# A change to a kernel

A Trainium2 kernel in Tile. Each change is traced through the code before it is run; then its result is given, and at the end why.

## The inputs

From the reference program:

~~~python
kernel_name = 'mk_adj_resnorm_d4_adj_256_8a2271'
~~~

The reference program's inputs, by name, type and shape:

~~~text
x: float32 [128, 64, 256]
adj: float32 [128, 64, 64]
nodemask: float32 [128, 64]
L0_gnn_W1: float32 [5, 256, 512]
L0_gnn_b1: float32 [5, 512]
L0_gnn_W2: float32 [5, 512, 256]
L0_gnn_b2: float32 [5, 256]
L0_gnn_fusion_w: float32 [5]
L1_gnn_W: float32 [256, 256]
L1_gnn_b: float32 [256]
L2_gnn_W: float32 [256, 256]
L2_gnn_conv_w: float32 [4]
L2_gnn_conv_b: float32 [1]
L3_gnn_weight: float32 [5, 256, 256]
L3_gnn_w_ih: float32 [768, 256]
L3_gnn_w_hh: float32 [768, 256]
L3_gnn_b_ih: float32 [768]
L3_gnn_b_hh: float32 [768]
~~~

## The kernel

This version passes the check below. Lines that stand in the diff are not repeated here, as marked.

~~~python
from contextlib import ExitStack
import numpy as np
import concourse.bass as bass
import concourse.tile as tile
from concourse import mybir
from concourse._compat import with_exitstack
F32 = mybir.dt.float32
AF = mybir.ActivationFunctionType
ALU = mybir.AluOpType
AX = mybir.AxisListType
PSUM = bass.MemoryType.PSUM
B, N, D, HID, L = 128, 64, 256, 512, 5
NG, NJ = 5, 25
GROUPS = [
    list(range(25)),
    [0, 1, 2, 3, 4, 5, 6, 7, 8],
    [0, 9, 10, 11, 12, 13, 14],
    [6, 7, 8, 12, 13, 14],
    [3, 4, 5, 9, 10, 11],
]
CB = 8
NCH = B // CB
NP = CB // 2
SB = 16
NS = B // SB
RUNS = [[(0, 25)], [(0, 9)], [(0, 1), (9, 6)], [(6, 3), (12, 3)], [(3, 3), (9, 3)]]
TILES = [(0, 4 * i, 4) for i in range(4)] + [(1, 8 * i, 8) for i in range(2)] + [(g, 0, SB) for g in (2, 3, 4)]
NT = len(TILES)
TROWS = [n * len(GROUPS[g]) for g, _, n in TILES]
TR = max(TROWS)
TOFF = [sum(TROWS[:t]) for t in range(NT)]
NC0 = sum(TROWS)
EPS_LN = 1e-5
@with_exitstack
def gnn_stack(
    ctx: ExitStack,
    tc: tile.TileContext,
    x: bass.AP,
    adj: bass.AP,
    maskT: bass.AP,
    w1: bass.AP,
    b1T: bass.AP,
    w2: bass.AP,
    b2: bass.AP,
    fusion_w: bass.AP,
    l1w: bass.AP,
    l1b: bass.AP,
    l2wT: bass.AP,
    conv_w: bass.AP,
    conv_b: bass.AP,
    wlT: bass.AP,
    wihT: bass.AP,
    whhT: bass.AP,
    bihT: bass.AP,
    bhhT: bass.AP,
    c_ident: bass.AP,
    c_pair: bass.AP,
    c_block0: bass.AP,
    c_eye0: bass.AP,
    out: bass.AP,
# ... lines 61 to 172 stand in the diff
        s = small.tile([p, n], F32, name=name + "s")
        nc.vector.tensor_add(s, v, z)
        r = small.tile([p, n], F32, name=name + "r")
        nc.gpsimd.tensor_tensor(r, s, mhalf[:p, :n], ALU.pow)
        o = small.tile([p, n], F32, name=name + "o")
        nc.vector.scalar_tensor_tensor(o, v, 0.0, r, op0=ALU.not_equal, op1=ALU.mult)
        return o
    def layernorm(y):
        st = small.tile([128, NP, 6], F32, name="st")
        mv = small.tile([128, NP, 2], F32, name="mv")
        for p in range(NP):
            nc.vector.bn_stats(st[:, p, :], y[:, p, :])
            nc.vector.bn_aggr(mv[:, p, :], st[:, p, :])
        ve = small.tile([128, NP], F32, name="ve")
        nc.vector.tensor_scalar(ve, mv[:, :, 1], EPS_LN, None, op0=ALU.add)
        rs = small.tile([128, NP], F32, name="rs")
        nc.gpsimd.tensor_tensor(rs, ve, mhalf[:, :NP], ALU.pow)
        for p in range(NP):
# ... lines 191 to 198 stand in the diff
                nc.tensor.matmul(
                    p[:, q * 128 : (q + 1) * 128], src[:, q, k * 128 : (k + 1) * 128], m[:, q, :], start=True, stop=True
                )
# ... lines 202 to 328 stand in the diff
        rdeg = small.tile([128, NP], F32, name="rdeg")
        nc.vector.tensor_scalar(rdeg, rsum, 1.0, None, op0=ALU.add)
        rinv = small.tile([128, NP], F32, name="rinv")
        nc.vector.tensor_scalar(rinv, rsum, 1e-9, None, op0=ALU.add)
        nc.vector.reciprocal(rinv, rinv)
        dinv1 = inv_sqrt(rdeg, NP, 128, "d1")
        A1 = work.tile([128, NP, 128], F32, name="A1", bufs=1)
        nc.vector.tensor_add(A1, Ab, ident[:, None, :].to_broadcast([128, NP, 128]))
        nc.vector.tensor_mul(A1, A1, dinv1[:, :, None].to_broadcast([128, NP, 128]))
        nc.vector.tensor_mul(Ab, Ab, rinv[:, :, None].to_broadcast([128, NP, 128]))
        yield
        AT1 = work.tile([128, NP, 128], F32, name="AT1", bufs=1)
        p = psum("pT1").rearrange("p (q n) -> p q n", q=NP)
        for q in range(NP):
            nc.tensor.transpose(p[:, q, :], A1[:, q, :], ident)
        nc.vector.tensor_mul(AT1, p, dinv1[:, :, None].to_broadcast([128, NP, 128]))
        poly = work.tile([128, NP, 128], F32, tag="poly", name="poly3", bufs=2)
        p = psum("pT2").rearrange("p (q n) -> p q n", q=NP)
        for q in range(NP):
            nc.tensor.transpose(p[:, q, :], Ab[:, q, :], ident)
        nc.vector.scalar_tensor_tensor(
            poly, p, cw[:, 3:4], cI[:, 2, None, :].to_broadcast([128, NP, 128]), op0=ALU.mult, op1=ALU.add
        )
        yield
        ag = gather(xt, AT1, "ag1")
        for k in (1, 0):
            p = psum("pp").rearrange("p (q n) -> p q n", q=NP)
            for q in range(NP):
                nc.tensor.matmul(p[:, q, :], Ab[:, q, :], poly[:, q, :], start=True, stop=True)
            poly = work.tile([128, NP, 128], F32, tag="poly", name=f"poly{k}", bufs=2)
            nc.vector.tensor_add(poly, p, cI[:, k, None, :].to_broadcast([128, NP, 128]))
        yield
        for u in range(NP // 2):
            p = psum("pd").rearrange("p (q d) -> p q d", q=2)
            for h in range(2):
                q = 2 * u + h
                for k in range(2):
                    nc.tensor.matmul(
                        p[:, h, :], ag[:, k, q * 128 : (q + 1) * 128], L1W[:, k, :], start=k == 0, stop=k == 1
                    )
            nc.vector.tensor_add(xt[:, 2 * u : 2 * u + 2, :], p, xt[:, 2 * u : 2 * u + 2, :])
        nc.vector.tensor_add(xt, xt, l1bs[:, None, :].to_broadcast([128, NP, D]))
        layernorm(xt)
        yield
        ag = gather(xt, poly, "ag2")
        yield
        for u in range(NP // 2):
            p = psum("pd").rearrange("p (q d) -> p q d", q=2)
            for h in range(2):
                q = 2 * u + h
                for k in range(2):
                    nc.tensor.matmul(
                        p[:, h, :], ag[:, k, q * 128 : (q + 1) * 128], L2W[:, k, :], start=k == 0, stop=k == 1
                    )
            v = work.tile([128, 2, D], F32, name="v", bufs=1)
            nc.scalar.activation(v, p, AF.Identity, bias=cb)
            nc.vector.scalar_tensor_tensor(v, v, 0.2, v, op0=ALU.mult, op1=ALU.max)
            nc.vector.tensor_add(xt[:, 2 * u : 2 * u + 2, :], v, xt[:, 2 * u : 2 * u + 2, :])
        layernorm(xt)
        state[c] = (xt, A01)
# ... lines 389 to 405 stand in the diff
                )
                for p, q, last in ((pn, 4 + j, True), (pr, j, False), (pz, 2 + j, False)):
                    for k in range(2):
# ... lines 409 to 444 stand in the diff
                    nc.tensor.transpose(p[:, q * 128 : (q + 1) * 128], hT[:, k, q * 128 : (q + 1) * 128], ident)
                pv = p.rearrange("p (q f) -> p q f", q=NP)
                f = slice(k * 128, (k + 1) * 128)
                if l < L - 1:
                    nc.scalar.copy(h[:, :, f], pv)
                else:
                    for q in range(NP):
                        nc.vector.scalar_tensor_tensor(
# ... lines 453 to 491 stand in the diff
    pair = np.repeat((b128[:, None] == np.arange(2)[None]).astype(np.float32), N, axis=1).reshape(128, 2, N)
    block = np.zeros((TR, 4, TR), np.float32)
    eye = np.zeros((TR, NT, NJ), np.float32)
    for t, (g, _, nb) in enumerate(TILES):
        graph = np.concatenate([np.repeat(np.arange(nb), n) for _, n in RUNS[g]])
        local = np.concatenate(
            [sum(m for _, m in RUNS[g][:i]) + np.tile(np.arange(n), nb) for i, (_, n) in enumerate(RUNS[g])]
        )
        r = TROWS[t]
        block[:r, min(g, 3), :r] = graph[:, None] == graph[None]
        eye[np.arange(r), t, local] = 1.0
    return {"ident": ident, "pair": pair, "block0": block, "eye0": eye}
def kernel(**inputs):
    import concourse.bacc as _bacc
    from concourse.bass_utils import run_bass_kernel_spmd as _run
    def columns(v, n):
        return np.asarray(v).reshape(n, 128).T
    given = {
        "x": inputs["x"],
        "adj": inputs["adj"],
        "maskT": columns(inputs["nodemask"], B // 2),
        "w1": inputs["L0_gnn_W1"],
        "b1T": columns(inputs["L0_gnn_b1"], NG * 4),
        "w2": inputs["L0_gnn_W2"],
        "b2": inputs["L0_gnn_b2"],
        "fusion_w": inputs["L0_gnn_fusion_w"],
        "l1w": inputs["L1_gnn_W"],
        "l1b": inputs["L1_gnn_b"],
        "l2wT": np.asarray(inputs["L2_gnn_W"]).T,
        "conv_w": inputs["L2_gnn_conv_w"],
        "conv_b": inputs["L2_gnn_conv_b"],
        "wlT": np.asarray(inputs["L3_gnn_weight"]).transpose(0, 2, 1),
        "wihT": np.asarray(inputs["L3_gnn_w_ih"]).T,
        "whhT": np.asarray(inputs["L3_gnn_w_hh"]).T,
        "bihT": columns(inputs["L3_gnn_b_ih"], 6),
        "bhhT": columns(inputs["L3_gnn_b_hh"], 6),
    }
    given.update({f"c_{k}": v for k, v in _constants().items()})
    nc = _bacc.Bacc("TRN2", target_bir_lowering=False, num_devices=1)
    arrays, args = {}, {}
    for name, v in given.items():
        a = np.ascontiguousarray(v)
        arrays[f"in_{name}_dram"] = a
        args[name] = nc.dram_tensor(f"in_{name}_dram", a.shape, mybir.dt.from_np(a.dtype), kind="ExternalInput").ap()
    args["out"] = nc.dram_tensor("out_0_dram", (B, N, D), F32, kind="ExternalOutput").ap()
    with tile.TileContext(nc) as tc:
        gnn_stack(tc, **args)
    r = _run(nc, [arrays], core_ids=[0])
    return r.results[0]["out_0_dram"]
~~~

## The check

Each version is built for the chip and then run in the instruction-level simulator with its race detector on. The run must end, and the outputs must be finite and agree with the reference within bounds. A version can fail by a data race, a semaphore race, a deadlock, NaN or inf, wrong values, a read of memory that it has not written, or a refusal by the build. The simulator fills memory that was never written with NaN and refuses most reads of bytes that still belong to an earlier tile. Tile gives a tile its slot at its first write; tiles of one tag take their slots in the order in which the code first writes them, while other ready work may be reordered; a deadlock over slots is found when the kernel is built.

## Change 1, to the kernel above

~~~diff
--- before.py
+++ after.py
@@ -61,112 +61,14 @@
 ):
     nc = tc.nc
     wp = ctx.enter_context(tc.tile_pool(name="wp", bufs=1))
-    work = ctx.enter_context(tc.tile_pool(name="work", bufs=1))
     small = ctx.enter_context(tc.tile_pool(name="small", bufs=2))
-    pg = ctx.enter_context(tc.tile_pool(name="pg", bufs=4, space=PSUM))
-    pt = ctx.enter_context(tc.tile_pool(name="pt", bufs=4, space=PSUM))
-    def const(src, shape, name, eng=None):
-        t = wp.tile(shape, F32, name=name)
+    dram = ctx.enter_context(tc.tile_pool(name="dram", bufs=1, space=bass.MemoryType.DRAM))
+    def const(src, shape, name, eng=None, pool=wp):
+        t = pool.tile(shape, F32, name=name)
         (eng or nc.sync).dma_start(t, src)
         return t
-    def spread(src, n, name, p=128):
-        return const(bass.AP(tensor=src.tensor, offset=src.offset, ap=[[0, p], [1, n]]), [p, n], name)
-    def psum(name):
-        return pt.tile([128, 512], F32, tag="pt", name=name)
-    xv = x.rearrange("(c p two) n d -> c (two n) p d", p=NP, two=2)
-    av = adj.rearrange("(c p two) n m -> c (two n) p m", p=NP, two=2)
-    ov = out.rearrange("(c p two) n d -> c (two n) p d", p=NP, two=2)
-    def load(c):
-        a64 = work.tile([128, NP, N], F32, name="a64", bufs=2)
-        nc.sync.dma_start(a64, av[c])
-        xt = work.tile([128, NP, D], F32, name="xt", bufs=3)
-        nc.sync.dma_start(xt, xv[c])
-        return a64, xt
-    a0 = [wp.tile([TR, NT, NJ], F32, name=f"a0_{i}") for i in range(2)]
-    for t in a0:
-        nc.vector.memset(t, 0.0)
-    A0 = wp.tile([TR, NT, TR], F32, name="A0")
-    nc.gpsimd.memset(A0, 0.0)
-    def load0(s):
-        xg = work.tile([TR, NT, D], F32, name="xg", bufs=1)
-        for t, (g, b0, nb) in enumerate(TILES):
-            b = slice(s * SB + b0, s * SB + b0 + nb)
-            row = 0
-            for f, n in RUNS[g]:
-                rows = slice(row, row + nb * n)
-                row += nb * n
-                col = 0
-                for fc, m in RUNS[g]:
-                    nc.sync.dma_start(a0[s % 2][rows, t, col : col + m], adj[b, f : f + n, fc : fc + m])
-                    col += m
-                nc.sync.dma_start(xg[rows, t, :], x[b, f : f + n, :])
-        return a0[s % 2], xg
-    loaded0 = {0: load0(0)}
-    loaded = {0: load(0), 1: load(1)}
-    ident = const(c_ident, [128, 128], "ident", nc.scalar)
-    pair = const(c_pair, [128, 2, N], "pair", nc.scalar)
-    eye0 = const(c_eye0, [TR, NT, NJ], "eye0", nc.scalar)
-    block0 = const(c_block0, [TR, 4, TR], "block0", nc.scalar)
-    b1 = const(b1T, [128, NG * 4], "b1", nc.scalar)
-    W1 = wp.tile([128, NG, 2, HID], F32, name="W1")
-    W2 = wp.tile([128, NG, 4, D], F32, name="W2")
-    for g in range(NG):
-        nc.scalar.dma_start(W1[:, g], w1[g].rearrange("(k p) e -> p k e", p=128))
-        nc.gpsimd.dma_start(W2[:, g], w2[g].rearrange("(k p) e -> p k e", p=128))
-    b2 = const(b2.rearrange("g (k p) -> p (g k)", p=128), [128, NG * 2], "b2")
-    fw = spread(fusion_w, NG, "fw")
-    cw = spread(conv_w, 4, "cw")
-    cb = spread(conv_b, 1, "cb")
-    l1bs = spread(l1b, D, "l1bs")
-    L1W = const(l1w.rearrange("(k p) e -> p k e", p=128), [128, 2, D], "L1W")
-    L2W = const(l2wT.rearrange("(k p) e -> p k e", p=128), [128, 2, D], "L2W")
-    WHH = const(whhT.rearrange("(k p) e -> p k e", p=128), [128, 2, 3 * D], "WHH", nc.gpsimd)
-    bih = const(bihT, [128, 6], "bih")
-    bhh = const(bhhT, [128, 6], "bhh")
-    mask = const(maskT, [128, B // 2], "mask")
-    mhalf = wp.tile([128, NT], F32, name="mhalf")
-    nc.vector.memset(mhalf, -0.5)
-    brz = wp.tile([128, 4], F32, name="brz")
-    nc.vector.tensor_add(brz, bih[:, 0:4], bhh[:, 0:4])
-    fm = small.tile([128, 1], F32, name="fm")
-    nc.vector.tensor_reduce(fm, fw, AX.X, ALU.max, negate=True)
-    fe = small.tile([128, NG], F32, name="fe")
-    nc.scalar.activation(fe, fw, AF.Exp, bias=fm)
-    fs = small.tile([128, 1], F32, name="fs")
-    nc.vector.reduce_sum(fs, fe, axis=AX.X)
-    fr = small.tile([128, 1], F32, name="fr")
-    nc.vector.reciprocal(fr, fs)
-    gw = wp.tile([128, NG], F32, name="gw")
-    nc.vector.tensor_scalar(gw, fe, fr, None, op0=ALU.mult)
-    gb2 = wp.tile([128, NG, 2], F32, name="gb2")
-    nc.vector.tensor_mul(gb2, b2.rearrange("p (g k) -> p g k", k=2), gw[:, :, None].to_broadcast([128, NG, 2]))
-    fusedT = wp.tile([128, 2, SB, N], F32, name="fusedT")
-    nc.gpsimd.memset(fusedT, 0.0)
-    cI = wp.tile([128, 3, 128], F32, name="cI")
-    for k in range(3):
-        nc.vector.tensor_scalar(cI[:, k, :], ident, cw[:, k : k + 1], None, op0=ALU.mult)
-    V = wp.tile([128, L, 2, 3 * D], F32, name="V")
-    def fold():
-        ih, wl = [], []
-        for q in range(3):
-            t = work.tile([128, 2, D], F32, tag="ew", name=f"ih{q}", bufs=7)
-            nc.gpsimd.dma_start(t, wihT[:, q * D : (q + 1) * D].rearrange("(k p) e -> p k e", p=128))
-            ih.append(t)
-        for l in range(L):
-            t = work.tile([128, 2, D], F32, tag="ew", name=f"wl{l}", bufs=7)
-            nc.gpsimd.dma_start(t, wlT[l].rearrange("(k p) e -> p k e", p=128))
-            wl.append(t)
-        yield
-        for l in range(L):
-            for j in range(2):
-                for q in range(3):
-                    p = psum("pf")
-                    for k in range(2):
-                        nc.tensor.matmul(
-                            p[:, :D], wl[l][:, k, j * 128 : (j + 1) * 128], ih[q][:, k, :], start=k == 0, stop=k == 1
-                        )
-                    nc.vector.tensor_copy(V[:, l, j, q * D : (q + 1) * D], p[:, :D])
-            yield
+    def spread(src, n, name, pool=wp):
+        return const(bass.AP(tensor=src.tensor, offset=src.offset, ap=[[0, 128], [1, n]]), [128, n], name, pool=pool)
     def inv_sqrt(v, n, p, name):
         z = small.tile([p, n], F32, name=name + "z")
         nc.vector.tensor_scalar(z, v, 0.0, None, op0=ALU.is_equal)
@@ -191,8 +93,268 @@
             nc.vector.tensor_scalar(
                 y[:, p, :], y[:, p, :], mv[:, p, 0:1], rs[:, p : p + 1], op0=ALU.subtract, op1=ALU.mult
             )
-    def gather(src, m, name):
-        a = work.tile([128, 2, NP * 128], F32, tag="ag", name=name, bufs=1)
+    def interleave(*gens):
+        gens = list(gens)
+        while gens:
+            for g in list(gens):
+                try:
+                    next(g)
+                except StopIteration:
+                    gens.remove(g)
+    xv = x.rearrange("(c p two) n d -> c (two n) p d", p=NP, two=2)
+    av = adj.rearrange("(c p two) n m -> c (two n) p m", p=NP, two=2)
+    ov = out.rearrange("(c p two) n d -> c (two n) p d", p=NP, two=2)
+    mhalf = wp.tile([128, NT], F32, name="mhalf")
+    nc.vector.memset(mhalf, -0.5)
+    x1 = [dram.tile([128, NP, D], F32, name=f"x1_{c}") for c in range(NCH)]
+    with ExitStack() as c0:
+        w0 = c0.enter_context(tc.tile_pool(name="w0", bufs=1))
+        work = c0.enter_context(tc.tile_pool(name="work0", bufs=1))
+        pt = c0.enter_context(tc.tile_pool(name="pt0", bufs=8, space=PSUM))
+        def psum(name):
+            return pt.tile([128, 512], F32, tag="pt", name=name)
+        a0 = [w0.tile([TR, NT, NJ], F32, name=f"a0_{i}") for i in range(2)]
+        for t in a0:
+            nc.vector.memset(t, 0.0)
+        A0 = w0.tile([TR, NT, TR], F32, name="A0")
+        nc.gpsimd.memset(A0, 0.0)
+        def load0(s):
+            xg = work.tile([TR, NT, D], F32, name="xg", bufs=2)
+            for t, (g, b0, nb) in enumerate(TILES):
+                b = slice(s * SB + b0, s * SB + b0 + nb)
+                row = 0
+                for f, n in RUNS[g]:
+                    rows = slice(row, row + nb * n)
+                    row += nb * n
+                    col = 0
+                    for fc, m in RUNS[g]:
+                        nc.sync.dma_start(a0[s % 2][rows, t, col : col + m], adj[b, f : f + n, fc : fc + m])
+                        col += m
+                    nc.sync.dma_start(xg[rows, t, :], x[b, f : f + n, :])
+            xt = []
+            for c in (2 * s, 2 * s + 1):
+                t = work.tile([128, NP, D], F32, name="xt0", bufs=4)
+                nc.sync.dma_start(t, xv[c])
+                xt.append(t)
+            return a0[s % 2], xg, xt
+        loaded = {0: load0(0)}
+        ident = const(c_ident, [128, 128], "ident", nc.scalar)
+        eye0 = const(c_eye0, [TR, NT, NJ], "eye0", nc.scalar, w0)
+        block0 = const(c_block0, [TR, 4, TR], "block0", nc.scalar, w0)
+        b1 = const(b1T, [128, NG * 4], "b1", nc.scalar, w0)
+        W1 = w0.tile([128, NG, 2, HID], F32, name="W1")
+        W2 = w0.tile([128, NG, 4, D], F32, name="W2")
+        for g in range(NG):
+            nc.scalar.dma_start(W1[:, g], w1[g].rearrange("(k p) e -> p k e", p=128))
+            nc.gpsimd.dma_start(W2[:, g], w2[g].rearrange("(k p) e -> p k e", p=128))
+        b2c = const(b2.rearrange("g (k p) -> p (g k)", p=128), [128, NG * 2], "b2", pool=w0)
+        fw = spread(fusion_w, NG, "fw", w0)
+        fm = small.tile([128, 1], F32, name="fm")
+        nc.vector.tensor_reduce(fm, fw, AX.X, ALU.max, negate=True)
+        fe = small.tile([128, NG], F32, name="fe")
+        nc.scalar.activation(fe, fw, AF.Exp, bias=fm)
+        fs = small.tile([128, 1], F32, name="fs")
+        nc.vector.reduce_sum(fs, fe, axis=AX.X)
+        fr = small.tile([128, 1], F32, name="fr")
+        nc.vector.reciprocal(fr, fs)
+        gw = w0.tile([128, NG], F32, name="gw")
+        nc.vector.tensor_scalar(gw, fe, fr, None, op0=ALU.mult)
+        gb2 = w0.tile([128, NG, 2], F32, name="gb2")
+        nc.vector.tensor_mul(gb2, b2c.rearrange("p (g k) -> p g k", k=2), gw[:, :, None].to_broadcast([128, NG, 2]))
+        F = w0.tile([128, 2, SB, N], F32, name="fusedT")
+        nc.gpsimd.memset(F, 0.0)
+        ready = {}
+        def prep(s):
+            a, xg, xt = loaded.pop(s)
+            ae = work.tile([TR, NT, NJ], F32, name="ae", bufs=1)
+            nc.vector.tensor_add(ae, a, eye0)
+            deg = small.tile([TR, NT], F32, name="deg")
+            nc.vector.tensor_reduce(deg, ae, AX.X, ALU.add)
+            dinv = inv_sqrt(deg, NT, TR, "d0")
+            nc.vector.tensor_mul(ae, ae, dinv[:, :, None].to_broadcast([TR, NT, NJ]))
+            yield
+            for ts, r, nb, n, m in ((slice(0, 4), 100, 4, 25, 0), (slice(4, 6), 72, 8, 9, 1)):
+                w = ts.stop - ts.start
+                nc.vector.tensor_mul(
+                    A0[:r, ts, :r].rearrange("p t (b n) -> p t b n", n=n),
+                    ae[:r, ts, None, :n].to_broadcast([r, w, nb, n]),
+                    block0[:r, None, m, :r].rearrange("p t (b n) -> p t b n", n=n).to_broadcast([r, w, nb, n]),
+                )
+            for t in range(6, NT):
+                r, m, o, c = TROWS[t], 2 if t == 6 else 3, 0, 0
+                for _, n in RUNS[TILES[t][0]]:
+                    nc.vector.tensor_mul(
+                        A0[:r, t, o : o + SB * n].rearrange("p (b n) -> p b n", n=n),
+                        ae[:r, t, None, c : c + n].to_broadcast([r, SB, n]),
+                        block0[:r, m, o : o + SB * n].rearrange("p (b n) -> p b n", n=n),
+                    )
+                    o, c = o + SB * n, c + n
+            yield
+            AT = work.tile([TR, NT, TR], F32, name="AT0", bufs=2)
+            for t0 in range(0, NT, 4):
+                n = min(4, NT - t0)
+                p = psum("pT")[:TR, : n * TR].rearrange("p (t n) -> p t n", t=n)
+                for t in range(n):
+                    nc.tensor.transpose(p[:, t, :], A0[:, t0 + t, :], ident[:TR, :TR])
+                nc.vector.tensor_mul(
+                    AT[:, t0 : t0 + n, :], p, dinv[:, t0 : t0 + n, None].to_broadcast([TR, n, TR])
+                )
+            yield
+            ag0 = work.tile([128, 2, NC0], F32, name="ag0", bufs=2)
+            half = TOFF[4]
+            for ts, o, w in ((range(4), 0, half), (range(4, NT), half, NC0 - half)):
+                for k in range(2):
+                    p = psum("pa0")
+                    for t in ts:
+                        r = TROWS[t]
+                        nc.tensor.matmul(
+                            p[:, TOFF[t] - o : TOFF[t] - o + r], xg[:r, t, k * 128 : (k + 1) * 128], AT[:r, t, :r],
+                            start=True, stop=True,
+                        )
+                    nc.scalar.copy(ag0[:, k, o : o + w], p[:, :w])
+                yield
+            ready[s] = AT, ag0, xt
+        def groups(s):
+            AT, ag0, xt = ready.pop(s)
+            hgs, s2s = {}, {}
+            def at(g):
+                ts = [t for t in range(NT) if TILES[t][0] == g]
+                return ts, TOFF[ts[0]], sum(TROWS[t] for t in ts)
+            def hidden(g):
+                _, o, w = at(g)
+                hg = work.tile([128, 4, w], F32, name="hg0" if g == 0 else "hg", bufs=1 if g == 0 else 2)
+                for e in range(4):
+                    p = psum("ph")[:, :w]
+                    for k in range(2):
+                        nc.tensor.matmul(
+                            p, W1[:, g, k, e * 128 : (e + 1) * 128], ag0[:, k, o : o + w], start=k == 0, stop=k == 1
+                        )
+                    nc.scalar.activation(hg[:, e, :], p, AF.Relu, bias=b1[:, g * 4 + e : g * 4 + e + 1])
+                hgs[g] = hg
+            def support(g):
+                ts, o, w = at(g)
+                hg, s2 = hgs.pop(g), []
+                for u in range(0, len(ts), 2):
+                    tu = ts[u : u + 2]
+                    p = psum("ps").rearrange("p (t d) -> p t d", t=2)
+                    r = TROWS[tu[0]]
+                    for h, t in enumerate(tu):
+                        for e in range(4):
+                            nc.tensor.matmul(
+                                p[:r, h, :], hg[:, e, TOFF[t] - o : TOFF[t] - o + r], W2[:, g, e, :],
+                                start=e == 0, stop=e == 3,
+                            )
+                    sv = work.tile([TR, 2, D], F32, name="s2", bufs=3)
+                    nc.scalar.copy(sv[:r, : len(tu), :], p[:r, : len(tu), :])
+                    s2 += [sv[:r, h, :] for h in range(len(tu))]
+                s2s[g] = s2
+            def add(g):
+                ts, o, w = at(g)
+                s2 = s2s.pop(g)
+                z = None if g == 0 else work.tile([128, 2, 144], F32, name="z0", bufs=2)
+                for k in range(2):
+                    p = psum("po")[:, :w]
+                    for u, t in enumerate(ts):
+                        r = TROWS[t]
+                        nc.tensor.matmul(
+                            p[:, TOFF[t] - o : TOFF[t] - o + r], s2[u][:, k * 128 : (k + 1) * 128], AT[:r, t, :r],
+                            start=True, stop=True,
+                        )
+                    nc.scalar.activation(
+                        F[:, k, :, 0:NJ] if g == 0 else z[:, k, :w],
+                        p.rearrange("p (b n) -> p b n", n=NJ) if g == 0 else p,
+                        AF.Relu, bias=gb2[:, g, k : k + 1], scale=gw[:, g : g + 1],
+                    )
+                if g:
+                    o = 0
+                    for f, n in RUNS[g]:
+                        v = F[:, :, :, f : f + n]
+                        nc.vector.tensor_add(v, v, z[:, :, o : o + SB * n].rearrange("p k (b n) -> p k b n", n=n))
+                        o += SB * n
+            for i in range(NG + 2):
+                for f, g in ((hidden, i), (support, i - 1), (add, i - 2)):
+                    if 0 <= g < NG:
+                        f(g)
+                        yield
+            ready[s, "x"] = xt
+        def residual(s):
+            for c, xt in zip((2 * s, 2 * s + 1), ready.pop((s, "x"))):
+                for t in range(NP // 2):
+                    p = psum("pse").rearrange("p (q d) -> p q d", q=2)
+                    for h in range(2):
+                        b = (c % 2) * CB + 4 * t + 2 * h
+                        for k in range(2):
+                            nc.tensor.transpose(
+                                p[:, h, k * 128 : (k + 1) * 128], F[:, k, b : b + 2, :].rearrange("p b n -> p (b n)"),
+                                ident,
+                            )
+                    nc.vector.tensor_add(xt[:, 2 * t : 2 * t + 2, :], p, xt[:, 2 * t : 2 * t + 2, :])
+                yield
+                layernorm(xt)
+                nc.sync.dma_start(x1[c], xt)
+                yield
+        for _ in prep(0):
+            pass
+        for s in range(NS):
+            beside = []
+            if s:
+                beside.append(residual(s - 1))
+            if s + 1 < NS:
+                loaded[s + 1] = load0(s + 1)
+                beside.append(prep(s + 1))
+            interleave(*beside, groups(s))
+        interleave(residual(NS - 1))
+    work = ctx.enter_context(tc.tile_pool(name="work", bufs=1))
+    pg = ctx.enter_context(tc.tile_pool(name="pg", bufs=4, space=PSUM))
+    pt = ctx.enter_context(tc.tile_pool(name="pt", bufs=4, space=PSUM))
+    def psum(name):
+        return pt.tile([128, 512], F32, tag="pt", name=name)
+    def load(c):
+        a64 = work.tile([128, NP, N], F32, name="a64", bufs=3)
+        nc.sync.dma_start(a64, av[c])
+        xt = work.tile([128, NP, D], F32, name="xt", bufs=6)
+        nc.sync.dma_start(xt, x1[c])
+        return a64, xt
+    loaded = {0: load(0), 1: load(1)}
+    pair = const(c_pair, [128, 2, N], "pair", nc.scalar)
+    cw = spread(conv_w, 4, "cw")
+    cb = spread(conv_b, 1, "cb")
+    l1bs = spread(l1b, D, "l1bs")
+    L1W = const(l1w.rearrange("(k p) e -> p k e", p=128), [128, 2, D], "L1W")
+    L2W = const(l2wT.rearrange("(k p) e -> p k e", p=128), [128, 2, D], "L2W")
+    WHH = const(whhT.rearrange("(k p) e -> p k e", p=128), [128, 2, 3 * D], "WHH", nc.gpsimd)
+    bih = const(bihT, [128, 6], "bih")
+    bhh = const(bhhT, [128, 6], "bhh")
+    mask = const(maskT, [128, B // 2], "mask")
+    brz = wp.tile([128, 4], F32, name="brz")
+    nc.vector.tensor_add(brz, bih[:, 0:4], bhh[:, 0:4])
+    cI = wp.tile([128, 3, 128], F32, name="cI")
+    for k in range(3):
+        nc.vector.tensor_scalar(cI[:, k, :], ident, cw[:, k : k + 1], None, op0=ALU.mult)
+    V = wp.tile([128, L, 2, 3 * D], F32, name="V")
+    def fold():
+        ih, wl = [], []
+        for q in range(3):
+            t = work.tile([128, 2, D], F32, tag="ew", name=f"ih{q}", bufs=12)
+            nc.gpsimd.dma_start(t, wihT[:, q * D : (q + 1) * D].rearrange("(k p) e -> p k e", p=128))
+            ih.append(t)
+        for l in range(L):
+            t = work.tile([128, 2, D], F32, tag="ew", name=f"wl{l}", bufs=12)
+            nc.gpsimd.dma_start(t, wlT[l].rearrange("(k p) e -> p k e", p=128))
+            wl.append(t)
+        yield
+        for l in range(L):
+            for j in range(2):
+                for q in range(3):
+                    p = psum("pf")
+                    for k in range(2):
+                        nc.tensor.matmul(
+                            p[:, :D], wl[l][:, k, j * 128 : (j + 1) * 128], ih[q][:, k, :], start=k == 0, stop=k == 1
+                        )
+                    nc.vector.tensor_copy(V[:, l, j, q * D : (q + 1) * D], p[:, :D])
+                yield
+    def gather(src, m, name, tag="ag"):
+        a = work.tile([128, 2, NP * 128], F32, tag=tag, name=name, bufs=3 if tag == "agg" else 2)
         for k in range(2):
             p = psum("pa")
             for q in range(NP):
@@ -202,127 +364,15 @@
             nc.scalar.copy(a[:, k, :], p)
         return a
     state = {}
-    def front0(s):
-        a, xg = loaded0.pop(s)
-        F = fusedT
-        ae = work.tile([TR, NT, NJ], F32, name="ae", bufs=1)
-        nc.vector.tensor_add(ae, a, eye0)
-        deg = small.tile([TR, NT], F32, name="deg")
-        nc.vector.tensor_reduce(deg, ae, AX.X, ALU.add)
-        dinv = inv_sqrt(deg, NT, TR, "d0")
-        nc.vector.tensor_mul(ae, ae, dinv[:, :, None].to_broadcast([TR, NT, NJ]))
-        A = A0
-        for ts, r, nb, n, m in ((slice(0, 4), 100, 4, 25, 0), (slice(4, 6), 72, 8, 9, 1)):
-            w = ts.stop - ts.start
-            nc.vector.tensor_mul(
-                A[:r, ts, :r].rearrange("p t (b n) -> p t b n", n=n),
-                ae[:r, ts, None, :n].to_broadcast([r, w, nb, n]),
-                block0[:r, None, m, :r].rearrange("p t (b n) -> p t b n", n=n).to_broadcast([r, w, nb, n]),
-            )
-        for t in range(6, NT):
-            r, m, o, c = TROWS[t], 2 if t == 6 else 3, 0, 0
-            for _, n in RUNS[TILES[t][0]]:
-                nc.vector.tensor_mul(
-                    A[:r, t, o : o + SB * n].rearrange("p (b n) -> p b n", n=n),
-                    ae[:r, t, None, c : c + n].to_broadcast([r, SB, n]),
-                    block0[:r, m, o : o + SB * n].rearrange("p (b n) -> p b n", n=n),
-                )
-                o, c = o + SB * n, c + n
-        yield
-        AT = work.tile([TR, NT, TR], F32, name="AT0", bufs=1)
-        for t0 in range(0, NT, 4):
-            n = min(4, NT - t0)
-            p = psum("pT")[:TR, : n * TR].rearrange("p (t n) -> p t n", t=n)
-            for t in range(n):
-                nc.tensor.transpose(p[:, t, :], A[:, t0 + t, :], ident[:TR, :TR])
-            nc.vector.tensor_mul(
-                AT[:, t0 : t0 + n, :], p, dinv[:, t0 : t0 + n, None].to_broadcast([TR, n, TR])
-            )
-        yield
-        ag0 = work.tile([128, 2, NC0], F32, name="ag0", bufs=1)
-        half = TOFF[4]
-        for k in range(2):
-            for ts, o, w in ((range(4), 0, half), (range(4, NT), half, NC0 - half)):
-                p = psum("pa0")
-                for t in ts:
-                    r = TROWS[t]
-                    nc.tensor.matmul(
-                        p[:, TOFF[t] - o : TOFF[t] - o + r], xg[:r, t, k * 128 : (k + 1) * 128], AT[:r, t, :r],
-                        start=True, stop=True,
-                    )
-                nc.scalar.copy(ag0[:, k, o : o + w], p[:, :w])
-            yield
-        for g in range(NG):
-            ts = [t for t in range(NT) if TILES[t][0] == g]
-            o, w = TOFF[ts[0]], sum(TROWS[t] for t in ts)
-            hg = work.tile([128, 4, w], F32, name="hg0" if g == 0 else "hg", bufs=1 if g == 0 else 2)
-            for e in range(4):
-                p = psum("ph")[:, :w]
-                for k in range(2):
-                    nc.tensor.matmul(
-                        p, W1[:, g, k, e * 128 : (e + 1) * 128], ag0[:, k, o : o + w], start=k == 0, stop=k == 1
-                    )
-                nc.scalar.activation(hg[:, e, :w], p, AF.Relu, bias=b1[:, g * 4 + e : g * 4 + e + 1])
-                if g == 0 and e == 1:
-                    yield
-            yield
-            s2 = []
-            for u in range(0, len(ts), 2):
-                tu = ts[u : u + 2]
-                p = psum("ps").rearrange("p (t d) -> p t d", t=2)
-                r = TROWS[tu[0]]
-                for h, t in enumerate(tu):
-                    for e in range(4):
-                        nc.tensor.matmul(
-                            p[:r, h, :], hg[:, e, TOFF[t] - o : TOFF[t] - o + r], W2[:, g, e, :],
-                            start=e == 0, stop=e == 3,
-                        )
-                sv = work.tile([TR, 2, D], F32, name="s2", bufs=2)
-                nc.scalar.copy(sv[:r, : len(tu), :], p[:r, : len(tu), :])
-                s2 += [sv[:r, h, :] for h in range(len(tu))]
-            yield
-            z = None if g == 0 else work.tile([128, 2, 144], F32, name="z0", bufs=1)
-            for k in range(2):
-                p = psum("po")[:, :w]
-                for u, t in enumerate(ts):
-                    r = TROWS[t]
-                    nc.tensor.matmul(
-                        p[:, TOFF[t] - o : TOFF[t] - o + r], s2[u][:, k * 128 : (k + 1) * 128], AT[:r, t, :r],
-                        start=True, stop=True,
-                    )
-                nc.scalar.activation(
-                    F[:, k, :, 0:NJ] if g == 0 else z[:, k, :w],
-                    p.rearrange("p (b n) -> p b n", n=NJ) if g == 0 else p,
-                    AF.Relu, bias=gb2[:, g, k : k + 1], scale=gw[:, g : g + 1],
-                )
-            if g:
-                o = 0
-                for f, n in RUNS[g]:
-                    v = F[:, :, :, f : f + n]
-                    nc.vector.tensor_add(v, v, z[:, :, o : o + SB * n].rearrange("p k (b n) -> p k b n", n=n))
-                    o += SB * n
-            yield
-    def front(c):
+    def mid(c):
         a64, xt = loaded.pop(c)
-        F = fusedT
-        for t in range(NP // 2):
-            p = psum("pse").rearrange("p (q d) -> p q d", q=2)
-            for h in range(2):
-                b = (c % 2) * CB + 4 * t + 2 * h
-                for k in range(2):
-                    nc.tensor.transpose(
-                        p[:, h, k * 128 : (k + 1) * 128], F[:, k, b : b + 2, :].rearrange("p b n -> p (b n)"), ident
-                    )
-            nc.vector.tensor_add(xt[:, 2 * t : 2 * t + 2, :], p, xt[:, 2 * t : 2 * t + 2, :])
-        layernorm(xt)
-        yield
         Ab = work.tile([128, NP, 128], F32, name="Ab", bufs=1)
         nc.vector.tensor_mul(
             Ab.rearrange("p q (b m) -> p q b m", b=2),
             a64[:, :, None, :].to_broadcast([128, NP, 2, N]),
             pair[:, None, :, :].to_broadcast([128, NP, 2, N]),
         )
-        A01 = work.tile([128, NP, 128], F32, name="A01", bufs=2)
+        A01 = work.tile([128, NP, 128], F32, name="A01", bufs=4)
         nc.vector.tensor_scalar(A01, Ab, 0.0, None, op0=ALU.not_equal)
         rsum = small.tile([128, NP], F32, name="rsum")
         nc.vector.tensor_reduce(rsum, a64, AX.X, ALU.add)
@@ -389,17 +439,16 @@
         yield
     def back(c):
         xt, A01 = state.pop(c)
-        hT = work.tile([128, 2, NP * 128], F32, tag="hT", name="hT", bufs=2)
+        hT = work.tile([128, 2, NP * 128], F32, tag="hT", name="hT", bufs=4)
         for k in range(2):
             p = psum("pT3")
             for q in range(NP):
                 nc.tensor.transpose(p[:, q * 128 : (q + 1) * 128], xt[:, q, k * 128 : (k + 1) * 128], ident)
             nc.scalar.copy(hT[:, k, :], p)
-        h = xt
+        agg = gather(xt, A01, "agg", "agg")
         yield
         for l in range(L):
-            agg = work.tile([128, 2, NP * 128], F32, tag="agg", name="agg", bufs=2)
-            hn = work.tile([128, 2, NP * 128], F32, tag="hT", name="hn", bufs=2)
+            hn = work.tile([128, 2, NP * 128], F32, tag="hT", name="hn", bufs=4)
             for j in range(2):
                 pr, pz, pn, pi = (
                     pg.tile([128, NP * 128], F32, tag="pg", name=f"p{s}") for s in ("r", "z", "n", "i")
@@ -409,36 +458,28 @@
                         nc.tensor.matmul(
                             p, WHH[:, k, q * 128 : (q + 1) * 128], hT[:, k, :], start=k == 0, stop=last and k == 1
                         )
-                if j == 0:
-                    for k in range(2):
-                        p = psum("pm")
-                        for q in range(NP):
-                            nc.tensor.matmul(
-                                p[:, q * 128 : (q + 1) * 128], h[:, q, k * 128 : (k + 1) * 128], A01[:, q, :],
-                                start=True, stop=True,
-                            )
-                        nc.scalar.copy(agg[:, k, :], p)
                 for p, q, first in ((pr, j, False), (pi, 4 + j, True), (pz, 2 + j, False)):
                     for k in range(2):
                         nc.tensor.matmul(
                             p, V[:, l, k, q * 128 : (q + 1) * 128], agg[:, k, :], start=first and k == 0, stop=k == 1
                         )
-                r = work.tile([128, NP * 128], F32, tag="ew", name="r", bufs=7)
+                r = work.tile([128, NP * 128], F32, tag="ew", name="r", bufs=12)
                 nc.scalar.activation(r, pr, AF.Sigmoid, bias=brz[:, j : j + 1])
                 nc.vector.scalar_tensor_tensor(r, pn, bhh[:, 4 + j : 5 + j], r, op0=ALU.add, op1=ALU.mult)
                 nc.vector.tensor_add(r, pi, r)
-                n = work.tile([128, NP * 128], F32, tag="ew", name="n", bufs=7)
+                n = work.tile([128, NP * 128], F32, tag="ew", name="n", bufs=12)
                 nc.scalar.activation(n, r, AF.Tanh, bias=bih[:, 4 + j : 5 + j])
-                z = work.tile([128, NP * 128], F32, tag="ew", name="zg", bufs=7)
+                z = work.tile([128, NP * 128], F32, tag="ew", name="zg", bufs=12)
                 nc.scalar.activation(z, pz, AF.Sigmoid, bias=brz[:, 2 + j : 3 + j])
-                d = work.tile([128, NP * 128], F32, tag="ew", name="d", bufs=7)
+                d = work.tile([128, NP * 128], F32, tag="ew", name="d", bufs=12)
                 nc.vector.tensor_sub(d, hT[:, j, :], n)
                 nc.vector.tensor_mul(d, d, z)
                 nc.vector.tensor_add(hn[:, j, :], d, n)
-                yield
+                if j == 0:
+                    yield
             hT = hn
             if l < L - 1:
-                h = work.tile([128, NP, D], F32, name="h", bufs=1)
+                h = work.tile([128, NP, D], F32, name="h", bufs=2)
             for k in range(2):
                 p = psum("pT4")
                 for q in range(NP):
@@ -453,39 +494,22 @@
                             xt[:, q, f], pv[:, q, :], mask[:, c * NP + q : c * NP + q + 1], xt[:, q, f],
                             op0=ALU.mult, op1=ALU.add,
                         )
+            if l < L - 1:
+                agg = gather(h, A01, "agg", "agg")
             yield
         layernorm(xt)
         nc.sync.dma_start(ov[c], xt)
-        yield
-    def interleave(*gens):
-        gens = list(gens)
-        while gens:
-            for g in list(gens):
-                try:
-                    next(g)
-                except StopIteration:
-                    gens.remove(g)
-    def take(gen, n):
-        for _ in range(n):
-            yield next(gen, None)
-    def both(*gens):
-        for g in gens:
-            yield from g
-    interleave(front0(0), fold())
-    interleave(front(0))
-    half = None
-    for c in range(NCH):
-        s = c // 2 + 1
-        if c + 2 < NCH:
-            loaded[c + 2] = load(c + 2)
-        if c % 2 == 0:
-            if s < NS:
-                loaded0[s] = load0(s)
-                half = front0(s)
-            beside = both(front(c + 1), take(half, 10) if s < NS else ())
-        else:
-            beside = both(half, front(c + 1)) if s < NS else ()
-        interleave(back(c), iter(beside))
+    interleave(mid(0), mid(1), fold())
+    for u in range(0, NCH, 2):
+        nxt = []
+        for c in (u + 2, u + 3):
+            if c < NCH:
+                loaded[c] = load(c)
+                nxt.append(mid(c))
+        a, b = back(u), back(u + 1)
+        next(a)
+        next(a)
+        interleave(b, a, *nxt)
 def _constants():
     ident = np.eye(128, dtype=np.float32)
     b128 = np.arange(128) // N
~~~

### Trace

1. Hunks in order.
- Hunk 1 removes the shared setup, moves `work` and the PSUM pools to later, adds pool `dram`, and gives `const` and `spread` a `pool` argument.
- Hunk 2 adds a scoped first phase: pools `w0`, `work0`, `pt0` (8 banks); generators `prep`, `groups`, `residual`; DRAM tiles `x1_{c}`. It then opens `work`, `pg` (4) and `pt` (4), reloads `xt` from `x1[c]`, and widens tags `ew` (12), `ag` (2), `agg` (3).
- Hunk 3 replaces `front0` and `front` by `mid(c)`; `A01` gets 4 buffers, `Ab` stays at `bufs=1`.
- Hunk 4: `hT` 4 buffers, first `agg` gathered before the layer loop.
- Hunk 5: `agg` matmuls leave the `j == 0` branch; `ew` names follow; `h` 2 buffers.
- Hunk 6: `agg` gathered at the end of each layer but the last; new driver runs `interleave(mid(0), mid(1), fold())`, then pairs of `back` with pairs of `mid`.

2. Space, per partition.
- `wp`: `V` 30720, `WHH` 6144, `L1W` and `L2W` 4096, `cI` 1536, `l1bs` 1024, `ident` and `pair` 1024, plus small ones: about 45 KB.
- `w0`: `W1` and `W2` 40960, `F` 8192, `A0` 4032 and small ones: about 58 KB.
- `work0`: `xg` 18432, `xt0` 16384, `ag0` 13568, `AT0` 8064, `hg0` 6400, `hg` 4608, `s2` 6144, `z0` 2304, `ae` about 900: about 77 KB.
- Phase one is near 180 KB and phase two near 165 KB. The Trainium skill's SBUF page leaves about 208 KiB, so both fit. PSUM is 8 banks, then 4 + 4, which matches the eight banks of the PSUM page.

3. Are `ready` entries present when popped? `for _ in prep(0): pass` runs to the end and sets `ready[0]`. At s=0 the interleave holds `prep(1)` and `groups(0)`; both run out, setting `ready[1]` and `ready[0, "x"]`. At s=1 `residual(0)` pops `(0, "x")` at its first step. At the last s=7 no `prep` is added, and `residual(7)` runs afterwards. All keys exist.

4. Does `groups(s)` overwrite `F` before `residual(s-1)` has read it? `residual` transposes chunk 2s-2 in round 1 and chunk 2s-1 in round 3. `groups` reaches `add(0)` as its sixth step: hidden 0; hidden 1, support 0; hidden 2, support 1, add 0. The reads come earlier in code, so the later write is a tracked write-after-read. `add(0)` rewrites columns 0:25 and the memset covers the rest.

5. Slots of phase one.
- `hg`, 2 slots: at i=3 `hidden(3)` precedes `support(2)`, so `hg2` and `hg3` are live, two.
- `s2`, 3 slots: `support(0)` makes two, `support(1)` one, and only then `add(0)` frees two. Exactly three.
- `xt0`, 4 slots: at s=1 `load0(2)` requests a fifth and sixth tile while the tiles of s=0 and s=1 are held; the tiles of s=0 are released by `residual(0)`, later in code. Does that close a cycle? `residual(0)` needs `F` from `groups(0)` and `pt` banks that precede anything tied to the new `xt0` tiles. `prep(2)` and `groups(1)` never read them. The load waits, the residual proceeds, and the slot frees.

6. `x1`: `residual` stores `x1[c]` from sync, and `load(c)` later reads the same pool tile. The Trainium skill's DMA page says one queue does not order two DMAs, so a completion wait is needed; these are pool tiles, whose dependency Tile tracks. Names `x1_{c}` differ, like `a0_{i}`, whose two tiles are live together. The bytes are written before they are read.

7. Phase two, first call: `interleave(mid(0), mid(1), fold())`. Two `mid` generators now advance alternately. Which of their tags have a single slot? `Ab`, `A1`, `AT1` and `v`. The printed steps of `mid` are:
- step 1: `Ab`, `A01`, degrees, `A1`, scaling of `Ab`, `yield`;
- step 2: `AT1`, `pT1`, `pT2` (transposes of `Ab`), `poly3`, `yield`;
- step 3: `gather(..., "ag1")`, two `pp` tiles with `nc.tensor.matmul(p[:, q, :], Ab[:, q, :], poly[:, q, :], ...)`, `poly1`, `poly0`, `yield`.

So `Ab` of chunk 0 has its last reader in step 3, the `pp` matmuls of k=0.

8. Code order of the first rounds, with m0 and m1 for the two chunks: m0 step 1, m1 step 1, fold loads; m0 step 2, m1 step 2, fold `pf`; m0 step 3, m1 step 3.

In m1 step 1, `nc.vector.tensor_mul(Ab.rearrange(...), ...)` is the first write of the second `Ab`, with `bufs=1`. It waits for the release of m0's `Ab`, which stands in code two rounds later. As in step 5, a late release alone is not a deadlock. The question is whether m0 steps 2 and 3 can proceed without m1 step 1.

9. m0 step 2 can: `pT1`, `pT2` are the first two tiles of tag `pt`, and `poly3` is the first of tag `poly`. m0 step 3 then needs `pa`, `pa`, `pp`, `pp` from tag `pt`. In code order that tag reads: m0 `pT1`, m0 `pT2`, m1 `pT1`, m1 `pT2`, three `pf`, m0 `pa`, and so on. Tiles of one tag are first written in code order, so m0's `pa` and `pp` come after m1's `pT1`.

m1's `pT1` is first written by `nc.tensor.transpose(p[:, q, :], A1[:, q, :], ident)`, with `A1` from `nc.vector.tensor_add(A1, Ab, ...)` of m1, so it needs m1's `Ab`. The ring is: m1 `Ab` waits for release of m0 `Ab`; that release waits for m0's `pp` matmuls; the `pp` tiles wait behind m1's `pT1`; m1's `pT1` waits for m1 `Ab`. The four slots of `pt` do not help, since order blocks rather than count.

10. Does another tag break or confirm the ring? Tag `poly`, `bufs=2`, reads m0 `poly3`, m1 `poly3`, m0 `poly1`. m0's k=0 matmul needs `poly1`, which is first written after m1's `poly3`, made from a transpose of m1's `Ab`. That is a second ring through the same slot. Reordering other ready work frees neither, since every remaining reader of m0's `Ab` sits behind one.

The earlier driver never had this: it ran `front(c + 1)` alone beside `back(c)`, which uses neither `Ab` nor `poly`.

11. Remaining places. `fold` holds 8 of 12 `ew` slots. In `back`, the two `next(a)` calls lead by one step; `hT` with 4, `agg` with 3 and `h` with 2 cover two chunks in flight. `A01` needs four: two in `back` and two in `mid`. The pairs `mid(u+2)`, `mid(u+3)` repeat the ring of step 9.

12. Weighing: sizes, keys, `F` ordering and the DRAM round trip hold. The one fault is the single `Ab` slot under two interleaved `mid` generators, present on every schedule that keeps tag order. The forecast is a slot deadlock reported at build, before any value is computed.

Verdict before the run: it deadlocks (chance of passing: 17 in 100).

### Result

The version deadlocked.

~~~text
DeadlockException: Deadlock detected!
Tile Ab_2996 (needed by I-2997, InstTensorTensor from kernel.py::370) is waiting for a slot of tag 'Ab' (without tag= or offset=, a tile's tag is its name) of pool 'work' (bufs=1); all of that tag's slots are held by Ab_2973.
Tile a64_4597 (needed by I-4598, InstDMACopy from kernel.py::314) is waiting for a slot of tag 'a64' (without tag= or offset=, a tile's tag is its name) of pool 'work' (bufs=3); all of that tag's slots are held by a64_2942, a64_3397, a64_3401.
Tile rinv_3571 (needed by I-3572, InstTensorScalarPtr from kernel.py::382) is waiting for a slot of tag 'rinv' (without tag= or offset=, a tile's tag is its name) of pool 'small' (bufs=2); all of that tag's slots are held by rinv_3004, rinv_3548.
Tile d1o_3580 (needed by I-3581, InstTensorScalarPtr from kernel.py::80) is waiting for a slot of tag 'd1o' (without tag= or offset=, a tile's tag is its name) of pool 'small' (bufs=2); all of that tag's slots are held by d1o_3013, d1o_3557.
Tile xt_5799 (needed by I-5800, InstDMACopy from kernel.py::316) is waiting for a slot of tag 'xt' (without tag= or offset=, a tile's tag is its name) of pool 'work' (bufs=6); all of that tag's slots are held by xt_2940, xt_2944, xt_3399, xt_3403, xt_4599, xt_4603.
If the tiles on a line above must be live at the same time, raise bufs= for their tag or give some of them another tag.
  line 561, in kernel: with tile.TileContext(nc) as tc:
~~~

## Trying a fix

Steps 8 to 10 already found this fault. `Ab_2996` is the second chunk's `Ab`, waiting on the single slot held by `Ab_2973`; the `a64`, `rinv`, `d1o` and `xt` lines queue behind it. Each of two interleaved `mid` generators needs its own slot; `A1` and `AT1` also cross a `yield` with one.

~~~diff
--- before.py
+++ after.py
@@ -367,5 +367,5 @@
     def mid(c):
         a64, xt = loaded.pop(c)
-        Ab = work.tile([128, NP, 128], F32, name="Ab", bufs=1)
+        Ab = work.tile([128, NP, 128], F32, name="Ab", bufs=2)
         nc.vector.tensor_mul(
             Ab.rearrange("p q (b m) -> p q b m", b=2),
@@ -383,10 +383,10 @@
         nc.vector.reciprocal(rinv, rinv)
         dinv1 = inv_sqrt(rdeg, NP, 128, "d1")
-        A1 = work.tile([128, NP, 128], F32, name="A1", bufs=1)
+        A1 = work.tile([128, NP, 128], F32, name="A1", bufs=2)
         nc.vector.tensor_add(A1, Ab, ident[:, None, :].to_broadcast([128, NP, 128]))
         nc.vector.tensor_mul(A1, A1, dinv1[:, :, None].to_broadcast([128, NP, 128]))
         nc.vector.tensor_mul(Ab, Ab, rinv[:, :, None].to_broadcast([128, NP, 128]))
         yield
-        AT1 = work.tile([128, NP, 128], F32, name="AT1", bufs=1)
+        AT1 = work.tile([128, NP, 128], F32, name="AT1", bufs=2)
         p = psum("pT1").rearrange("p (q n) -> p q n", q=NP)
         for q in range(NP):
~~~

With two slots, both chunks' `Ab`, `A1` and `AT1` can be live, so each tile is released before a third is written in code. `poly` and `ag` stay within two, and `v` lives inside one step. The extra three slots cost 6144 bytes per partition on about 165 KB, well inside 208 KiB. The remaining risk is a fault in values or races that the deadlock hid, chiefly in the `x1` round trip; the phase-two counts otherwise hold. Chance of passing: 86 in 100.

The patched version passed the check.

The pass confirms that separate slots let the paired `mid` generators finish, and that no second fault showed in the `x1` round trip under the check; the patched version was not run on a chip. It cures the fault, keeps the pairing and gives up only 6144 bytes per partition. The `A1` and `AT1` hunks were not tested alone, so the need for them is not proven.

## Why change 1 failed

The check's own text supplies the deciding rule: tiles of one tag are first written in code order, so free slots of `pt` do not let a later tile overtake an earlier one that cannot yet be written. In the passing kernel `Ab` at `bufs=1` was safe because only one `front` ran at a time.

On a chip. The build stops while the instructions are being ordered, so no program exists and nothing reaches a chip.

The trace in hindsight. The cause was reached: step 9 closes the ring, and step 8 supplies the code order it needs. Step 10's second ring through `poly` also follows from the code.

One step is false. Step 11 says "the two `next(a)` calls lead by one step"; each call advances one `yield`, so `a` enters the interleave two steps ahead, and the lead is one only between `b`'s turn and `a`'s. Nothing in the verdict rests on it.

Recounted and right: 18432 for `xg`, 13568 for `ag0`, `add(0)` as sixth step. The first result settles the question of step 8: steps 2 and 3 of `mid(0)` cannot both proceed without step 1 of `mid(1)`. The patched version's pass bears out steps 2 to 6 as far as the check reaches, the `x1` round trip included.

To carry over. When a change interleaves two instances of a generator that used to run alone, take each tag held across a `yield` that has fewer slots than the instances hold together (here `bufs=1`), write out the shared tags in code order, and see whether its last reader stands behind a tile that the second instance can write only once it has that slot.
